# A change to a kernel

A Trainium2 kernel in Tile for eight cores. Each change is traced through the code before it is run; then its result is given, and at the end why.

## The inputs

From the reference program:

~~~python
kernel_name = 'mk_perceiver_d1_seqx_r4_c0166e'
~~~

The reference program's inputs, by name, type and shape, before any split over the cores:

~~~text
x: bfloat16 [8, 64, 256]
ctx_768: bfloat16 [8, 1601, 192]
L0_xattn_Wq: bfloat16 [256, 1024]
L0_xattn_Wk: bfloat16 [192, 1024]
L0_xattn_Wv: bfloat16 [192, 1024]
L0_xattn_Wo: bfloat16 [1024, 256]
L0_xattn_bo: bfloat16 [256]
L0_attn_norm_w: bfloat16 [256]
L0_attn_x_proj_w: bfloat16 [144, 256]
L0_attn_dt_proj_w: bfloat16 [256, 16]
L0_attn_dt_proj_b: bfloat16 [256]
L0_attn_A_log: bfloat16 [256, 64]
L0_attn_D: bfloat16 [256]
L0_attn_out_proj_w: bfloat16 [256, 256]
L0_ffn_weight: bfloat16 [256, 256]
L0_ffn_bias: bfloat16 [256]
~~~

## The kernel

This version passes the check below.

~~~python
import math
from concourse import mybir
BF = mybir.dt.bfloat16
F = mybir.dt.float32
I32 = mybir.dt.int32
ACT = mybir.ActivationFunctionType
OP = mybir.AluOpType
AX = mybir.AxisListType
KT = 13
LAST = 1601 - 12 * 128
nq = 32
PLAN = {"start": "ABA", "un": "CW", "pu": "B", "uta": "C", "pot": "ABA", "ot": "CB", "p1": "CABw", "sq": "C",
        "pv": "W", "f": "AA", "xrd": "BC", "pdt": "BCW", "az": "ABW", "dt": "l", "puu": "W", "u": "raCbc"}
PW = 416
C0 = 16
def input_shard_spec():
    b = ("core_a", "core_b", "hbm")
    return {"x": (b, None, None), "ctx_768": (b, None, None)}
def kernel(tc, ins, outs):
    nc = tc.nc
    V, S, G, T = nc.vector, nc.scalar, nc.gpsimd, nc.tensor
    out = outs[0]
    sb_cm = tc.sbuf_pool(name="sb", bufs=1)
    sb = sb_cm.__enter__()
    ps_cm = tc.psum_pool(name="ps", bufs=1)
    ps = ps_cm.__enter__()
    tiles = {}
    def tl(shape, dt, name):
        if name not in tiles:
            tiles[name] = sb.tile(shape, dt, name=name)
        return tiles[name]
    def pt(shape, dt, name, tag="gen", bufs=3):
        return ps.tile(shape, dt, name=name, tag=tag, bufs=bufs)
    S.preload_act_table_set("natural_log_exp_and_others")
    x_in = tl([65, 256], BF, "x_in")
    ctx = tl([128, 6, PW], BF, "ctx")
    ctxl = tl([LAST, 200], BF, "ctxl")
    wq = tl([128, 2, 1024], BF, "wq")
    wk = tl([96, 2, 1024], BF, "wk")
    wv = tl([96, 2, 1024], BF, "wv")
    wo = tl([128, 8, 256], BF, "wo")
    nw = tl([128, 2], BF, "nw")
    xpd = tl([16, 256], BF, "xpd")
    xbc = tl([128, 256], BF, "xbc")
    dtw = tl([128, 2, 16], BF, "dtw")
    dtb = tl([128, 256], BF, "dtb")
    alog = tl([128, 2, 64], BF, "alog")
    dD = tl([128, 2], BF, "dD")
    opw = tl([128, 2, 256], BF, "opw")
    fw = tl([128, 2, 256], BF, "fw")
    fb = tl([1, 256], BF, "fb")
    idf = tl([128, 128], F, "idf")
    V.memset(idf[:], 0.0)
    G.affine_select(out=idf[:], in_=idf[:], compare_op=OP.not_equal, fill=1.0, base=0,
                    pattern=[[-1, 128]], channel_multiplier=1)
    idb = tl([128, 128], BF, "idb")
    G.tensor_copy(idb[:], idf[:])
    zeros = tl([128, 512], BF, "zeros")
    V.memset(zeros[:], 0.0)
    eps = tl([128, 3], F, "eps")
    V.memset(eps[:, 2:3], -math.log(7.5))
    V.memset(eps[:, 0:1], 1e-5)
    V.memset(eps[:, 1:2], 1e-11)
    V.memset(ctx[:, :, C0 - 1:C0], 1.0)
    V.memset(ctx[:, :, C0 + 384:C0 + 385], 1.0)
    V.memset(ctxl[:, 0:1], 1.0)
    ones1 = tl([1, 64], BF, "ones1")
    V.memset(ones1[:], 1.0)
    onec = tl([128, 1], F, "onec")
    V.memset(onec[:], 1.0)
    V.memset(dtb[:], 0.0)
    ones = tl([128, nq], BF, "ones")
    V.memset(ones[:], 1.0)
    idx = tl([65, 64], BF, "idx")
    V.memset(idx[64:65], 1.0)
    G.tensor_copy(idx[0:64], idf[0:64, 0:64])
    meanb = tl([128, 128], BF, "meanb")
    V.memset(meanb[:], 1.0 / 256)
    def row(nm):
        return ins[nm][:].rearrange("(o d) -> o d", o=1)
    cx = ins["ctx_768"]
    main = cx[0, 0:1536, :].rearrange("(p t) c -> p (t c)", p=128)
    D = nc.sync.dma_start
    D(out=x_in[0:64], in_=ins["x"][0, :, :])
    D(out=wk[:], in_=ins["L0_xattn_Wk"][:, :].rearrange("(k p) f -> p k f", p=96))
    D(out=wq[:], in_=ins["L0_xattn_Wq"][:, :].rearrange("(k p) f -> p k f", p=128))
    for i in range(2):
        D(out=ctx[:, 3 * i:3 * i + 3, C0:C0 + 384],
          in_=main[:, 1152 * i:1152 * i + 1152].rearrange("p (t c) -> p t c", c=384))
    D(out=ctxl[:, 1:193], in_=cx[0, 1536:1601, :])
    D(out=xpd[:], in_=ins["L0_attn_x_proj_w"][0:16, :])
    D(out=xbc[:], in_=ins["L0_attn_x_proj_w"][16:144, :])
    D(out=dtw[:], in_=ins["L0_attn_dt_proj_w"][:, :].rearrange("(k p) r -> p k r", p=128))
    D(out=opw[:], in_=ins["L0_attn_out_proj_w"][:, :].rearrange("(k p) d -> p k d", p=128))
    with nc.allow_non_contiguous_dma(reason="small vectors"):
        D(out=nw[:], in_=ins["L0_attn_norm_w"][:].rearrange("(k p) -> p k", p=128))
        D(out=dD[:], in_=ins["L0_attn_D"][:].rearrange("(k p) -> p k", p=128))
    D(out=wv[:], in_=ins["L0_xattn_Wv"][:, :].rearrange("(k p) f -> p k f", p=96))
    D(out=wo[:], in_=ins["L0_xattn_Wo"][:, :].rearrange("(k p) d -> p k d", p=128))
    D(out=x_in[64:65], in_=row("L0_xattn_bo"))
    D(out=dtb[0:1], in_=row("L0_attn_dt_proj_b"))
    D(out=alog[:], in_=ins["L0_attn_A_log"][:, :].rearrange("(k p) n -> p k n", p=128))
    D(out=fw[:], in_=ins["L0_ffn_weight"][:, :].rearrange("(k p) d -> p k d", p=128))
    D(out=fb[:], in_=row("L0_ffn_bias"))
    def ctx_rows(kt, n, aug):
        if kt == 12:
            return ctxl[0:n, 0:193] if aug else ctxl[0:n, 1:193]
        o = C0 + 192 * (kt % 2)
        if not aug:
            return ctx[0:n, kt // 2, o:o + 192]
        return ctx[0:n, kt // 2, o - 1:o + 192] if kt % 2 == 0 else ctx[0:n, kt // 2, o:o + 193]
    def rows_of(kt):
        return 128 if kt < 12 else LAST
    order = tc.manual_schedule(engines={mybir.EngineType.PE})
    order.__enter__()
    st1 = tl([64, 6], F, "st1")
    V.bn_stats(st1[:], x_in[0:64])
    mv1 = tl([64, 2], F, "mv1")
    V.bn_aggr(mv1[:], st1[:])
    rs1 = tl([64, 1], F, "rs1")
    S.activation(rs1[:], mv1[:, 1:2], ACT.Ln, bias=eps[0:64, 0:1])
    S.activation(rs1[:], rs1[:], ACT.Exp, scale=-0.5)
    xn1 = tl([64, 256], BF, "xn1")
    V.tensor_scalar(xn1[:], x_in[0:64], mv1[:, 0:1], rs1[:], op0=OP.subtract, op1=OP.mult)
    warm = pt([128, 512], F, "warm")
    for _ in range(6):
        T.matmul(warm[:], lhsT=zeros[:, 0:128], rhs=zeros[:], start=True, stop=True)
    px = pt([128, 2, 64], BF, "px")
    for k in range(2):
        T.transpose(px[:, k, :], xn1[:, k * 128:(k + 1) * 128], idb[0:64, 0:64])
    xn1T = tl([128, 2, 64], BF, "xn1T")
    V.tensor_copy(xn1T[:], px[:])
    wkT = tl([128, 8, 192], BF, "wkT")
    for g in range(2):
        pw = pt([128, 4, 192], BF, "pw")
        for i in range(4):
            hp = 4 * g + i
            for k in range(2):
                T.transpose(pw[:, i, k * 96:(k + 1) * 96], wk[:, k, hp * 128:(hp + 1) * 128], idb[0:96, 0:96])
        (S.copy if g else V.tensor_copy)(wkT[:, 4 * g:4 * g + 4, :], pw[:])
    qT = tl([128, 8, 64], BF, "qT")
    for g in range(2):
        pq = pt([128, 4, 64], F, "pq")
        for i in range(4):
            hp = 4 * g + i
            for k in range(2):
                T.matmul(pq[:, i, :], lhsT=wq[:, k, hp * 128:(hp + 1) * 128], rhs=xn1T[:, k, :],
                         start=(i == 0 and k == 0), stop=(k == 1), skip_group_check=True)
        (V.tensor_copy if g else S.copy)(qT[:, 4 * g:4 * g + 4], pq[:])
    ctxT = tl([96, 2, KT * 128], BF, "ctxT")
    def ctx_transpose(k0, k1):
        pc = pt([96, 2, 4, 128], BF, "pc")
        for kt in range(k0, k1):
            n = rows_of(kt)
            for k in range(2):
                T.transpose(pc[:, k, kt - k0, 0:n], ctx_rows(kt, n, False)[:, k * 96:(k + 1) * 96], idb[0:n, 0:n])
        for k in range(2):
            for lo, hi, w in ((k0, min(k1, 12), 128), (max(k0, 12), k1, LAST)):
                if lo < hi:
                    src = pc[:, k, lo - k0:hi - k0, 0:w]
                    dst = ctxT[:, k, lo * 128:lo * 128 + (hi - lo) * w].rearrange("p (a b) -> p a b", b=w)
                    V.tensor_copy(dst, src)
    ctx_transpose(0, 4)
    qt = [tl([96, 2, 2, 8, nq], BF, "qt%d" % i) for i in range(2)]
    later = []
    for k in range(2):
        for h2 in range(2):
            pqt = pt([96, 8, 64], F, "pqt", tag="u", bufs=2) if k else pt([96, 8, 64], F, "pqt")
            r = slice(h2 * 64, h2 * 64 + 64)
            for hp in range(8):
                T.matmul(pqt[:, hp, :], lhsT=wkT[r, hp, k * 96:(k + 1) * 96], rhs=qT[r, hp, :],
                         start=(hp == 0), stop=True, skip_group_check=True)
            (V.tensor_copy if h2 else S.copy)(qt[0][:, k, h2], pqt[:, :, 0:nq])
            later.append((qt[1][:, k, h2], pqt[:, :, nq:2 * nq]))
    def prep_scan_weights():
        nwf = tl([128, 2], F, "nwf")
        G.tensor_copy(nwf[:], nw[:])
        xbcT = tl([128, 2, 192], BF, "xbcT")
        pp = pt([128, 2, 128], BF, "pp")
        for k in range(2):
            T.transpose(pp[:, k, :], xbc[:, k * 128:(k + 1) * 128], idb[:])
        for k in range(2):
            V.tensor_scalar(xbcT[:, k, 0:128], pp[:, k, :], nwf[:, k:k + 1], None, op0=OP.mult)
            G.tensor_copy(xbcT[:, k, 128:192], xbcT[:, k, 64:128])
        yield
        dtwT = tl([16, 256], BF, "dtwT")
        pd = pt([16, 2, 128], BF, "pd")
        for k in range(2):
            T.transpose(pd[:, k, :], dtw[:, k, :], idb[:])
        V.tensor_copy(dtwT[:], pd[:].rearrange("p k d -> p (k d)"))
        yield
        yield
        opwT = tl([128, 2, 256], BF, "opwT")
        po = pt([128, 2, 256], BF, "po")
        for k in range(2):
            for o in range(2):
                T.transpose(po[:, k, o * 128:(o + 1) * 128], opw[:, o, k * 128:(k + 1) * 128], idb[:])
        dDf = tl([128, 2], F, "dDf")
        G.tensor_copy(dDf[:], dD[:])
        for k in range(2):
            V.tensor_scalar(opwT[:, k, :], po[:, k, :], dDf[:, k:k + 1], None, op0=OP.mult)
        opwp = tl([128, 2, 2, 128], BF, "opwp")
        for o in range(2):
            for h in range(2):
                for f in range(2):
                    src = opw[:, o, f * 128:f * 128 + 128].rearrange("p (r h w j) -> p h w r j", r=4, h=2, w=2)[:, h]
                    G.tensor_copy(opwp[:, o, h, f * 64:f * 64 + 64].rearrange("p (w r j) -> p w r j", w=2, r=4), src)
        yield
        yield
        wdl = tl([128, 2, 256], BF, "wdl")
        pl = pt([128, 2, 256], F, "pl")
        for k in range(2):
            T.matmul(pl[:, k, :], lhsT=xpd[:, k * 128:(k + 1) * 128], rhs=dtwT[:], start=True, stop=True,
                     skip_group_check=True)
        for k in range(2):
            V.tensor_scalar(wdl[:, k, :], pl[:, k, :], nwf[:, k:k + 1], None, op0=OP.mult)
        yield
        yield
        opwS = tl([128, 2, 256], BF, "opwS")
        pn = pt([128, 2, 256], BF, "pn")
        for k in range(2):
            for o in range(2):
                T.transpose(pn[:, k, o * 128:(o + 1) * 128], opwp[:, o, k, :], idb[:])
        V.tensor_copy(opwS[:], pn[:])
        sel = tl([128, 2, 2, 4, 8], BF, "sel")
        for c in range(2):
            G.tensor_copy(sel[:, :, c], idf[:].rearrange("p (g x h t) -> p x h g t", x=2, h=2, t=8)[:, 0])
        expA = tl([128, 2, 64], BF, "expA")
        S.activation(expA[:], alog[:], ACT.Exp)
        m16 = tl([128, 16], BF, "m16")
        m8 = tl([128, 8], BF, "m8")
        mrh = tl([128, 8], BF, "mrh")
        mg = tl([128, 8], F, "mg")
        with nc.allow_low_precision(reason="zeros and ones"):
            V.tensor_reduce(m16[:], idf[:].rearrange("p (g j) -> p j g", g=8), axis=AX.X, op=OP.add)
            V.tensor_reduce(m8[:], idf[:].rearrange("p (g j) -> p j g", g=16), axis=AX.X, op=OP.add)
            V.tensor_reduce(mrh[:], idf[:].rearrange("p (g j) -> p g j", g=8), axis=AX.X, op=OP.add)
        V.tensor_reduce(mg[:], idf[:].rearrange("p (h g j) -> p g h j", h=2, g=8), axis=AX.XY, op=OP.add)
        mk1 = tl([128, 16, 34], BF, "mk1")
        mk2 = tl([128, 8, 32], BF, "mk2")
        G.tensor_copy(mk1[:], m16[:].unsqueeze(2).to_broadcast([128, 16, 34]))
        G.tensor_copy(mk2[:], m8[:].unsqueeze(2).to_broadcast([128, 8, 32]))
        expAm = tl([128, 2, 8, 64], BF, "expAm")
        for f in range(2):
            G.tensor_tensor(expAm[:, f], expA[:, f].unsqueeze(1).to_broadcast([128, 8, 64]),
                            mrh[:].unsqueeze(2).to_broadcast([128, 8, 64]), op=OP.mult)
        for i in range(2):
            G.memset(tl([128, 4, 128], BF, "lb%d" % i)[:], 0.0)
            G.memset(tl([128, 4, 153], BF, "cbd%d" % i)[:], 0.0)
            G.memset(tl([128, 128], BF, "u%d" % i)[:], 0.0)
            G.memset(tl([128, 2, 2, 64], BF, "uT%d" % i)[:], 0.0)
            G.memset(tl([128, 2, 2, 64], BF, "xrD%d" % i)[:], 0.0)
            G.memset(tl([128, 2, 34], BF, "dtr%d" % i)[:], 1e36)
    def quantize(src, p, nb, dst, tag):
        am = tl([p, nb], F, "am" + tag)
        V.tensor_reduce(am[:], src, axis=AX.X, op=OP.max, apply_absolute_value=True)
        sc = tl([p, nb], F, "sc" + tag)
        V.tensor_scalar(sc[:], am[:], 1.0 / 7.5, 1e-30, op0=OP.mult, op1=OP.max)
        rc = tl([p, nb], F, "rc" + tag)
        V.reciprocal(rc[:], sc[:])
        v = tl([p, nb, 32], F, "v" + tag)
        V.tensor_tensor(v[:], src, rc[:].unsqueeze(2).to_broadcast([p, nb, 32]), op=OP.mult)
        to_grid(v, p, nb, sc, dst, tag)
    def to_grid(v, p, nb, sc, dst, tag):
        m = tl([p, nb, 32], F, "m" + tag)
        V.tensor_scalar(m[:].bitcast(I32), v[:].bitcast(I32), 0x7F800000, None, op0=OP.bitwise_and)
        V.tensor_scalar(m[:], m[:], 1.0, 1.5 * 2.0 ** 20, op0=OP.max, op1=OP.mult)
        V.scalar_tensor_tensor(v[:], v[:], -(2.0 ** -20), m[:], op0=OP.add, op1=OP.add)
        V.tensor_tensor(v[:], v[:], m[:], op=OP.subtract)
        V.tensor_tensor(dst, v[:], sc[:].unsqueeze(2).to_broadcast([p, nb, 32]), op=OP.mult)
    def prep_centred():
        woc = tl([128, 8, 256], BF, "woc")
        wom = tl([128, 8], F, "wom")
        junk = tl([128, 256], BF, "junk")
        for g in range(8):
            S.activation(junk[:], wo[:, g, :], ACT.Copy, scale=1.0 / 256, accum_out=wom[:, g:g + 1])
        xc = tl([65, 2, 256], BF, "xc")
        xcf = tl([65, 256], F, "xcf")
        xm = tl([65, 1], F, "xm")
        S.activation(junk[0:65], x_in[:], ACT.Copy, scale=1.0 / 256, accum_out=xm[:])
        for g in range(4):
            w = slice(2 * g, 2 * g + 2)
            G.tensor_tensor(woc[:, w, :], wo[:, w, :], wom[:, w].unsqueeze(2).to_broadcast([128, 2, 256]),
                            op=OP.subtract)
        G.tensor_tensor(xcf[:], x_in[:], xm[:].to_broadcast([65, 256]), op=OP.subtract)
        G.tensor_copy(xc[:, 0], xcf[:])
        G.tensor_tensor(xc[:, 1], xcf[:], xc[:, 0], op=OP.subtract)
    def prep_ffn_weights():
        wd = tl([128, 2, 256], BF, "wd")
        quantize(fw[:].rearrange("p k (b e) -> p (k b) e", e=32), 128, 16,
                 wd[:].rearrange("p k (b e) -> p (k b) e", e=32), "w")
        prep_centred()
        for _ in range(9):
            yield
        wdT = tl([128, 2, 256], BF, "wdT")
        po = pt([128, 2, 256], BF, "po")
        for k in range(2):
            for o in range(2):
                T.transpose(po[:, k, o * 128:(o + 1) * 128], wd[:, o, k * 128:(k + 1) * 128], idb[:])
        V.tensor_copy(wdT[:], po[:])
    den = tl([128, 8], F, "den")
    def run(work):
        for _ in work:
            pass
    def new_u():
        return [pt([128, 2, 256], F, "U", tag="u", bufs=2) for _ in range(2)]
    def ucol(kt):
        return slice(1, 194) if kt % 2 else slice(0, 193)
    def attend(i, work=None, first=0, drain=True):
        U = new_u()
        p, work = {}, work or iter(())
        drop = 0 if drain else 1
        def scores(kt):
            n = rows_of(kt)
            if i == 0 and kt == 0:
                for dst, src in later:
                    V.tensor_copy(dst, src)
            if i == 0 and kt in (2, 4, 7):
                ctx_transpose(*{2: (4, 6), 4: (6, 10), 7: (10, 13)}[kt])
            s = pt([128, 512], F, "s", tag="s", bufs=3)
            for k in range(2):
                T.matmul(s[0:n, :], lhsT=ctxT[:, k, kt * 128:kt * 128 + n],
                         rhs=qt[i][:, k].rearrange("p a b q -> p (a b q)"), start=(k == 0), stop=(k == 1))
            p[kt] = sb.tile([128, 512], BF, name="p", bufs=4)
            S.activation(p[kt][0:n, :], s[0:n, :], ACT.Exp, scale=0.125)
        for kt in range(-2, KT):
            if kt + 2 < KT:
                scores(kt + 2)
            if kt < 0:
                continue
            if first <= kt < KT - drop:
                next(work, None)
            n = rows_of(kt)
            for j in range(4):
                T.matmul(U[j // 2][:, j % 2, ucol(kt)], lhsT=p[kt][0:n, j * 128:(j + 1) * 128],
                         rhs=ctx_rows(kt, n, True), start=(kt == 0 and j % 2 == 0), stop=(kt == KT - 1),
                         skip_group_check=True)
            if first <= kt < KT - drop:
                next(work, None)
        if drain:
            run(work)
        return U
    def attend_max(i):
        U = new_u()
        for j in range(4):
            qcols = qt[i][:].rearrange("p k a b q -> p k (a b q)")
            mx = tl([128, 4], F, "rowmax")
            sp = []
            for b in range(4):
                w = min(512, 1601 - 512 * b)
                s = pt([128, 512], F, "smax", tag="gen" if b < 3 else "s", bufs=3)
                for k in range(2):
                    T.matmul(s[:, 0:w], lhsT=qcols[:, k, j * 128:(j + 1) * 128],
                             rhs=ctxT[:, k, 512 * b:512 * b + w], start=(k == 0), stop=(k == 1))
                V.tensor_reduce(mx[:, b:b + 1], s[:, 0:w], axis=AX.X, op=OP.max)
                sp.append(s)
            nm = tl([128, 1], F, "nm")
            V.tensor_reduce(nm[:], mx[:], axis=AX.X, op=OP.max)
            V.tensor_scalar(nm[:], nm[:], -0.125, None, op0=OP.mult)
            pr = tl([128, 1601], BF, "pr")
            for b in range(4):
                w = min(512, 1601 - 512 * b)
                S.activation(pr[:, 512 * b:512 * b + w], sp[b][:, 0:w], ACT.Exp, bias=nm[:], scale=0.125)
            for kt in range(KT):
                n = rows_of(kt)
                pp = pt([128, 128], BF, "pp", tag="s", bufs=3)
                T.transpose(pp[0:n, :], pr[:, kt * 128:kt * 128 + n], idb[:])
                p = tl([128, 128], BF, "pT%d" % (kt % 2))
                V.tensor_copy(p[0:n, :], pp[0:n, :])
                T.matmul(U[j // 2][:, j % 2, ucol(kt)], lhsT=p[0:n, :], rhs=ctx_rows(kt, n, True),
                         start=(kt == 0 and j % 2 == 0), stop=(kt == KT - 1), skip_group_check=True)
        return U
    x1T = tl([128, 2, 2, 2, 64], BF, "x1T")
    lnT = tl([128, 2, 2, 64], BF, "lnT")
    yx = tl([128, 2, 2, 64], BF, "yx")
    mean = tl([128, 128], F, "mean")
    V.memset(mean[:], 1.0 / 256)
    def finish_attention(i, U):
        rows = slice(i * nq, (i + 1) * nq)
        rden = tl([128, 4], F, "rden%d" % i)
        un = [tl([128, 2, 192], BF, "un%d%d" % (i, b)) for b in range(2)]
        for b in range(2):
            dd = den[:, i * 4 + 2 * b:i * 4 + 2 * b + 2]
            V.tensor_reduce(dd, U[b][:, :, 0:194:193], axis=AX.X, op=OP.add)
            V.reciprocal(rden[:, 2 * b:2 * b + 2], dd)
        for jj in range(2):
            V.tensor_scalar(un[0][:, jj, :], U[0][:, jj, 1:193], rden[:, jj:jj + 1], None, op0=OP.mult)
            S.activation(un[1][:, jj, :], U[1][:, jj, 1:193], ACT.Copy, scale=rden[:, 2 + jj:3 + jj])
        yield
        yield "un"
        uT = tl([96, 2, 16, nq], BF, "uTa%d" % i)
        pu = [pt([96, 4, 128], BF, "pu") for _ in range(2)]
        for k in range(2):
            for j in range(4):
                T.transpose(pu[k][:, j, :], un[j // 2][:, j % 2, k * 96:(k + 1) * 96], idb[:])
        yield "pu"
        for k in range(2):
            V.tensor_copy(uT[:, k].rearrange("p h q -> p (h q)"),
                                                   pu[k][:].rearrange("p a b -> p (a b)"))
        yield "uta"
        yield
        yield
        poT = pt([128, 8, nq], F, "poT")
        for k in range(2):
            for hp in range(8):
                for h2 in range(2):
                    h = 2 * hp + h2
                    T.matmul(poT[h2 * 64:h2 * 64 + 64, hp, :], lhsT=wv[:, k, h * 64:(h + 1) * 64],
                             rhs=uT[:, k, h2 * 8 + hp, :], start=(k == 0 and hp == 0), stop=(k == 1),
                             skip_group_check=True)
        oT = tl([128, 8, nq], BF, "oT%d" % i)
        (S.copy if i else V.tensor_copy)(oT[:], poT[:])
        yield "pot"
        yield
        yield
        woc, xc = tiles["woc"], tiles["xc"]
        pc = pt([128, 2, nq], F, "pc")
        for k in range(2):
            for j in range(2):
                T.matmul(pc[:, k, :], lhsT=xc[:, j, k * 128:k * 128 + 128], rhs=idx[:, rows],
                         start=(k + j == 0), stop=False, skip_group_check=True)
        yield "ot"
        for k in range(2):
            for hp in range(8):
                T.matmul(pc[:, k, :], lhsT=woc[:, hp, k * 128:k * 128 + 128], rhs=oT[:, hp, :],
                         start=False, stop=(hp == 7), skip_group_check=True)
        tiles["p1"] = pc, oT
    def rows_out(i, oT):
        rows = slice(i * nq, (i + 1) * nq)
        n = str(i)
        p1 = pt([128, 2, nq], F, "p1")
        for k in range(2):
            T.matmul(p1[:, k, :], lhsT=x_in[:, k * 128:k * 128 + 128], rhs=idx[:, rows],
                     start=(k == 0), stop=False, skip_group_check=True)
        for k in range(2):
            for hp in range(8):
                T.matmul(p1[:, k, :], lhsT=wo[:, hp, k * 128:k * 128 + 128], rhs=oT[:, hp, :],
                         start=False, stop=(hp == 7), skip_group_check=True)
        xs = tl([128, 2, nq], F, "xs" + n)
        S.copy(xs[:], p1[:])
        G.tensor_copy(x1T[:, 0, :, :, rows], xs[:].unsqueeze(2).to_broadcast([128, 2, 2, nq]))
        G.tensor_tensor(x1T[:, 1, :, :, rows], xs[:].unsqueeze(2).to_broadcast([128, 2, 2, nq]),
                        x1T[:, 0, :, :, rows], op=OP.subtract)
    def scan_front(i, p1):
        rows = slice(i * nq, (i + 1) * nq)
        n = str(i)
        pc, oT = p1
        sq = tl([128, 2, nq], BF, "sq" + n)
        S.activation(sq[:], pc[:], ACT.Square)
        c = tl([128, 2, nq], F, "cen" + n)
        S.copy(c[:], pc[:])
        yield "p1"
        yield
        if i == 0:
            rows_out(i, oT)
        yield "sq"
        pv = pt([128, nq], F, "pv")
        for k in range(2):
            T.matmul(pv[:], lhsT=meanb[:], rhs=sq[:, k], start=(k == 0), stop=(k == 1))
        yield "pv"
        f2 = tl([128, nq], F, "f2" + n)
        S.activation(f2[:], pv[:], ACT.Ln, bias=eps[:, 1:2], scale=1.0 + 1e-6)
        S.activation(f2[:], f2[:], ACT.Exp, scale=-0.5)
        f1 = tl([128, nq], F, "f1" + n)
        S.activation(f1[:], pv[:], ACT.Ln, bias=eps[:, 0:1])
        S.activation(f1[:], f1[:], ACT.Exp, scale=-0.5)
        yield
        yield "f"
        xrD = tiles["xrD" + n]
        xrT = xrD[:, :, 0, 0:nq]
        V.tensor_tensor(xrD[:, :, :, 0:nq], c[:].unsqueeze(2).to_broadcast([128, 2, 2, nq]),
                        f2[:].unsqueeze(1).unsqueeze(1).to_broadcast([128, 2, 2, nq]), op=OP.mult)
        xw = tl([128, 2, nq], BF, "xw" + n)
        G.tensor_tensor(xw[:], xrT, nw[:].unsqueeze(2).to_broadcast([128, 2, nq]), op=OP.mult)
        lt = tl([128, 2, nq], BF, "lt" + n)
        G.tensor_tensor(lt[:], c[:], f1[:].unsqueeze(1).to_broadcast([128, 2, nq]), op=OP.mult)
        G.tensor_copy(lnT[:, :, :, rows], lt[:].unsqueeze(2).to_broadcast([128, 2, 2, nq]))
        wdl, xbcT = tiles["wdl"], tiles["xbcT"]
        yield "xrd"
        yield
        yield
        pdt = pt([128, 2, nq], F, "pdt")
        for kk in range(2):
            T.matmul(pdt[:, kk, :], lhsT=dtb[:, kk * 128:(kk + 1) * 128], rhs=ones[:],
                     start=(kk == 0), stop=False, skip_group_check=True)
        for kk in range(2):
            for k in range(2):
                T.matmul(pdt[:, kk, :], lhsT=wdl[:, k, kk * 128:(kk + 1) * 128], rhs=xrT[:, k, :],
                         start=False, stop=(k == 1), skip_group_check=True)
        pbc = pt([128, 128], F, "pbc")
        for k in range(2):
            T.matmul(pbc[:, 0:64], lhsT=xrD[:, k].rearrange("p h t -> p (h t)"), rhs=xbcT[:, k, 0:64],
                     start=(k == 0), stop=(k == 1), skip_group_check=True)
        for k in range(2):
            T.matmul(pbc[:, 64:64 + nq], lhsT=xbcT[:, k, 64:192], rhs=xrT[:, k, :],
                     start=False, stop=(k == 1), skip_group_check=True)
        yield "pdt"
        az = tl([128, 2, nq], F, "az" + n)
        S.activation(az[:], pdt[:], ACT.Abs)
        S.activation(az[:], az[:], ACT.Exp, scale=-1.0)
        S.activation(az[:], az[:], ACT.Ln, bias=1.0)
        yield
        yield "az"
        dt = tl([128, 2, nq], BF, "dt" + n)
        V.scalar_tensor_tensor(dt[:], pdt[:], 0.0, az[:], op0=OP.max, op1=OP.add)
        uT = tiles["uT" + n]
        V.tensor_tensor(uT[:, :, :, 0:nq], dt[:].unsqueeze(2).to_broadcast([128, 2, 2, nq]),
                        xw[:].unsqueeze(2).to_broadcast([128, 2, 2, nq]), op=OP.mult)
        dtr = tiles["dtr" + n]
        o = 1 - i
        V.tensor_copy(dtr[:, :, 1:nq + 1 - o], dt[:, :, o:])
        yield "dt"
        lb, cbd, mg = tiles["lb" + n], tiles["cbd" + n], tiles["mg"]
        bs = tl([128, 64], BF, "bs" + n)
        S.copy(bs[:], pbc[:, 0:64])
        for h in range(2):
            r = slice(h * 64, h * 64 + nq)
            G.tensor_tensor(lb[r, :, h * 64:h * 64 + 64], bs[r].unsqueeze(1).to_broadcast([nq, 4, 64]),
                            mg[r, 0:4].unsqueeze(2).to_broadcast([nq, 4, 64]), op=OP.mult)
        for h in range(2):
            r = slice(h * 64, h * 64 + 64)
            S.copy(cbd[r].rearrange("p g (a b) -> p g a b", b=17)[:, :, 0:8, h * 8],
                   pbc[r, 64:64 + nq].rearrange("p (g t) -> p g t", g=4))
        yield "ut"
        yield
        yield
        pu = pt([128, 2, 128], BF, "puu")
        for h in range(2):
            T.transpose(pu[:, h, :], uT[:, h].rearrange("p h t -> p (h t)"), idb[:])
        yield "puu"
        u = tiles["u" + n]
        for h in range(2):
            r = slice(h * 64, h * 64 + nq)
            (S.copy if h else V.tensor_copy)(
                u[r].rearrange("p (g j) -> p g j", j=16),
                pu[r].rearrange("p f (r h j) -> p (f r) h j", h=2, j=16)[:, :, h, :])
        yield "u"
        yield
        if i:
            rows_out(i, oT)
    def scan(i):
        n = str(i)
        seg = nq + i
        mk1, mk2, expAm = tiles["mk1"], tiles["mk2"], tiles["expAm"]
        dtr, u, lb, cbd = tiles["dtr" + n], tiles["u" + n], tiles["lb" + n], tiles["cbd" + n]
        rows = slice(i * nq, (i + 1) * nq)
        H = tl([128, 128, seg], BF, "H" + n)
        got = []
        def outputs(lo, hi, t0=0, t1=8):
            if not got:
                got.append(pt([128, 128], F, "yR"))
            yR = got[0]
            for t in range(t0, t1):
                for g in range(4):
                    T.matmul(yR[g * 32:g * 32 + 32, lo:hi], lhsT=cbd[:, g, t * 16:t * 16 + 32],
                             rhs=H[:, lo:hi, g * 8 + t + i], start=(t == 0 and lo == 0), stop=(t == 7),
                             skip_group_check=True, tile_position=(0, g * 32))
        b1, b2, es, pbs = {}, {}, {}, {}
        def left(q):
            f, w = q // 2, q % 2
            E = V if q == 0 else G
            if True:
                bd1 = sb.tile([128, 8, 34], BF, name="bd1", bufs=3)
                E.tensor_tensor(bd1[:, :, 0:seg], mk1[:, w * 8:w * 8 + 8, 0:seg],
                                dtr[:, f, 0:seg].unsqueeze(1).to_broadcast([128, 8, seg]), op=OP.mult)
                b1[q] = bd1
        def right(q):
            f, w = q // 2, q % 2
            E = V if q == 0 else G
            if True:
                bd2 = sb.tile([128, 8, 4, 8], BF, name="bd2", bufs=3)
                uv = u[:, f * 64:f * 64 + 64].rearrange("p (r w j) -> p w r j", r=4, w=2)[:, w]
                E.tensor_tensor(bd2[:], mk2[:].rearrange("p t (r j) -> p t r j", r=4),
                                uv.unsqueeze(1).to_broadcast([128, 8, 4, 8]), op=OP.mult)
                b2[q] = bd2
        def decays(c):
            q, r = c // 4, c % 4
            f = q // 2
            if q not in b1:
                left(q)
            pa = pt([128, 8, seg], F, "pa", tag="gen" if tiles["inside"] else "s", bufs=3)
            T.matmul(pa[:], lhsT=expAm[:, f, 2 * r:2 * r + 2, :].rearrange("p h n -> p (h n)"),
                     rhs=b1[q][:, :, 0:seg], start=True, stop=True)
            if r == 2 and q < 3:
                left(q + 1)
                right(q + 1)
            es[c] = sb.tile([128, 8 * seg], BF, name="e", bufs=6)
            S.activation(es[c][:], pa[:].rearrange("p d t -> p (d t)"), ACT.Exp, scale=-1.0)
        def inputs(c):
            q, r = c // 4, c % 4
            d0 = c * 8
            if q not in b2:
                right(q)
            if tiles["inside"] or tiles["early"]:
                pb = pt([128, 8, seg], F, "pb")
            else:
                pb = pt([128, 8, seg], F, "pb", tag="u", bufs=2)
            if i:
                T.matmul(pb[:, :, 0], lhsT=idb[:], rhs=tiles["H0"][:, d0:d0 + 8, nq - 1],
                         start=True, stop=True, skip_group_check=True)
            for g in range(4):
                T.matmul(pb[:, :, i + g * 8:i + g * 8 + 8].rearrange("p d t -> p t d"), lhsT=lb[:, g, :],
                         rhs=b2[q][:, :, r, :], start=(g == 0 and not i), stop=True, skip_group_check=True)
            pbs[c] = pb
        def states(c):
            d0 = c * 8
            pb = pbs.pop(c)
            V.tensor_tensor_scan(H[:, d0:d0 + 8, :].rearrange("p d t -> p (d t)"), es[c][:],
                                 pb[:].rearrange("p d t -> p (d t)"), 0.0, op0=OP.mult, op1=OP.add)
        pos = {"A": 0, "B": 0, "C": 0}
        def do(what):
            c = pos[what]
            if c < 16:
                pos[what] += 1
                {"A": decays, "B": inputs, "C": states}[what](c)
            return c < 16
        tiles["ctl%d" % i] = do, pos, left, right
        if i and tiles["early"]:
            yield
        while pos["C"] < 16:
            if pos["A"] == pos["C"]:
                do("A")
            if tiles["inside"]:
                yield
            if pos["A"] <= pos["C"] + (not tiles["inside"]):
                do("A")
            c = pos["C"]
            if c < 16:
                if pos["B"] == c:
                    do("B")
                do("C")
                if i and c >= 12:
                    outputs(0, 96, 2 * c - 24, 2 * c - 22)
                yield
        if i == 0:
            tiles["done"] = True
            yield
            for t in range(0, 8, 4):
                outputs(0, 128, t, t + 4)
                yield
                yield
        else:
            outputs(96, 128)
            keep_warm(512)
        yS = tl([128, 128], BF, "yS")
        (V.tensor_copy if i else S.copy)(yS[:], got[0][:])
        yield
        pyt = pt([128, 2, 2, nq], F, "pyt", tag="u", bufs=2)
        T.matmul(pyt[:].rearrange("p h c t -> p (h c t)"), lhsT=yS[:],
                 rhs=tiles["sel"][:].rearrange("p h c g t -> p (h c g t)"), start=True, stop=True)
        if i:
            keep_warm(512)
            keep_warm(256)
        yield
        (V.tensor_copy if i else S.copy)(yx[:, :, :, rows], pyt[:])
    mine = tl([64, 256], BF, "mine")
    px = []
    def finish_early():
        p0, p1 = pt([128, 256], F, "px0"), pt([128, 128], F, "px1")
        px[:] = [p0[:], p1[:]]
        for k in range(2):
            for j in range(2):
                T.matmul(px[0][:, k * 128:k * 128 + 128], lhsT=x1T[:, j, k].rearrange("p c q -> p (c q)"), rhs=idb[:],
                         start=(k + j == 0), stop=False, skip_group_check=True)
        yield
        for k in range(2):
            for j in range(2):
                T.matmul(px[1][k * 64:k * 64 + 64, :], lhsT=x1T[:, j, k, 0, :], rhs=idb[:],
                         start=(j == 0), stop=False, skip_group_check=True)
        yield
        yield from terms(tiles["opwT"], lnT, False)
    def terms(w, lhs, stop):
        for k in range(2):
            T.matmul(px[0], lhsT=lhs[:, k].rearrange("p c q -> p (c q)"), rhs=w[:, k], start=False,
                     stop=(stop and k == 1), skip_group_check=True)
        yield
        for k in range(2):
            for c in range(2):
                T.matmul(px[1][c * 64:c * 64 + 64, :], lhsT=lhs[:, k, c, :], rhs=w[:, k, c * 128:(c + 1) * 128],
                         start=False, stop=(stop and k == 1), skip_group_check=True)
    def finish():
        run(terms(tiles["opwS"], yx, True))
        for _ in range(10):
            keep_warm(512)
        st = tl([128, 6], F, "st3")
        V.bn_stats(st[:], px[0])
        mv = tl([128, 2], F, "mv3")
        V.bn_aggr(mv[:], st[:])
        lv = tl([128, 1], F, "lv3")
        rs = tl([128, 2], F, "rs3")
        S.activation(lv[:], mv[:, 1:2], ACT.Ln, bias=eps[:, 0:1])
        S.activation(rs[:, 0:1], lv[:], ACT.Exp, scale=-0.5, bias=eps[:, 2:3])
        S.activation(rs[:, 1:2], lv[:], ACT.Exp, scale=-0.5)
        v = tl([128, 4, 32], F, "vx")
        V.tensor_scalar(v[:].rearrange("p b e -> p (b e)"), px[1], mv[:, 0:1], None, op0=OP.subtract)
        am = tl([128, 4], F, "amx")
        V.tensor_reduce(am[:], v[:], axis=AX.X, op=OP.max, apply_absolute_value=True)
        sc = tl([128, 4], F, "scx")
        V.tensor_scalar(sc[:], am[:], rs[:, 0:1], 1e-30, op0=OP.mult, op1=OP.max)
        rc = tl([128, 4], F, "rcx")
        V.reciprocal(rc[:], sc[:])
        V.scalar_tensor_tensor(v[:], v[:], rs[:, 1:2], rc[:].unsqueeze(2).to_broadcast([128, 4, 32]),
                               op0=OP.mult, op1=OP.mult)
        xd = tl([128, 4, 32], BF, "xd")
        to_grid(v, 128, 4, sc, xd[:], "x")
        pxd = pt([128, 2, 64], BF, "pxd")
        T.transpose(pxd[:].rearrange("p c q -> p (c q)"), xd[:].rearrange("p b e -> p (b e)"), idb[:])
        xdT = tl([128, 2, 64], BF, "xdT")
        V.tensor_copy(xdT[:], pxd[:])
        res = px[0][0:64, :]
        T.matmul(res, lhsT=ones1[:], rhs=fb[:], start=False, stop=False, skip_group_check=True)
        for k in range(2):
            T.matmul(res, lhsT=xdT[:, k, :], rhs=tiles["wdT"][:, k, :], start=False, stop=(k == 1),
                     skip_group_check=True)
        V.tensor_copy(mine[:], res)
    def after_attention(i, U):
        yield from finish_attention(i, U)
        yield from scan_front(i, tiles["p1"])
    def prep():
        yield from prep_scan_weights()
        yield from prep_ffn_weights()
    def paced(work):
        for step in work:
            if step is None:
                yield
    def both(*works):
        for w in works:
            yield from w
    U0 = attend(0, prep(), 2)
    tail = paced(after_attention(0, U0))
    next(tail)
    tiles["inside"], tiles["done"], tiles["early"] = True, False, False
    scan0 = both(tail, scan(0))
    U1 = attend(1, scan0, 1, False)
    tiles["inside"] = False
    order.__exit__(None, None, None)
    def guard():
        okd = tl([128, 8], F, "okd")
        oke = tl([128, 8], F, "oke")
        G.tensor_scalar(okd[:], den[:], 1e-18, None, op0=OP.is_ge)
        G.tensor_scalar(oke[:], den[:], 1e18, None, op0=OP.is_le)
        G.tensor_tensor(okd[:], okd[:], oke[:], op=OP.mult)
        yield
        pok = pt([1, 1], F, "pok", tag="u", bufs=2)
        for j in range(8):
            T.matmul(pok[:], lhsT=okd[:, j:j + 1], rhs=onec[:], start=(j == 0), stop=(j == 7))
        yield
        oki = tl([1, 1], I32, "oki")
        S.copy(oki[:], pok[:])
    def keep_warm(n):
        if "idle" not in tiles:
            tiles["idle"] = pt([128, 512], F, "idle", tag="s", bufs=3)
        T.matmul(tiles["idle"][:, 0:n], lhsT=idb[:], rhs=zeros[:, 0:n], start=True, stop=True)
    def fill(plan):
        do0, do1 = tiles["ctl0"][0], tiles["ctl1"][0]
        for a in plan:
            if a in "wW":
                keep_warm(512 if a == "W" else 256)
            elif a == "l":
                tiles["ctl1"][2](0)
            elif a == "r":
                tiles["ctl1"][3](0)
            else:
                (do0 if a in "ABC" else do1)(a.upper())
    with tc.manual_schedule(engines={mybir.EngineType.PE, mybir.EngineType.DVE, mybir.EngineType.Activation,
                                     mybir.EngineType.Pool}):
        chain = after_attention(1, U1)
        tiles["early"] = True
        scan1 = scan(1)
        next(scan1)
        fill(PLAN["start"])
        for step in chain:
            if step == "un":
                tiles["early"] = False
            fill(PLAN.get(step, ""))
        while tiles["ctl0"][1]["C"] < 16:
            fill("ABCW")
        extra = both(scan0, finish_early(), guard())
        for k in range(1, 16):
            next(scan1)
            if next(extra, extra) is extra:
                keep_warm(256)
        run(extra)
        run(scan1)
    with tc.manual_schedule(engines={mybir.EngineType.PE}):
        finish()
    good = nc.values_load(tiles["oki"][0:1, 0:1], min_val=0, max_val=1024)
    with tc.If(good < 1024, preferred_fallthrough_block=False):
        for i in range(2):
            run(after_attention(i, attend_max(i)))
            run(scan(i))
        run(finish_early())
        finish()
    ps_cm.__exit__(None, None, None)
    every = tl([64, 8, 256], BF, "every")
    with tc.collective(replica_groups=[list(range(8))], shared_outs=[every[:]], sems=1) as cc:
        (recv,) = cc.sems
        cc.remote_dma_broadcast_einops(every[:], mine[:], remote_sem=recv, repeat="R p f -> S p R f")
        cc.wait_inc(recv, 16, acquire=[every[:]])
    nc.sync.dma_start(out=out[:, :, :].rearrange("b q d -> q b d"), in_=every[:])
    sb_cm.__exit__(None, None, None)
~~~

## The check

Each version is built for the chip and then run in the instruction-level simulator with its race detector on. The run must end, and the outputs must be finite and agree with the reference within bounds. A version can fail by a data race, a semaphore race, a deadlock, NaN or inf, wrong values, a read of memory that it has not written, or a refusal by the build. The simulator fills memory that was never written with NaN and refuses most reads of bytes that still belong to an earlier tile. Tile gives a tile its slot at its first write; tiles of one tag take their slots in the order in which the code first writes them, while other ready work may be reordered; a deadlock over slots is found when the kernel is built. The race detector takes semaphore waits and drains, with what follows from them, as order. Queue order serves between TensorE's matmuls and transposes, except in the row-tile case below; on another engine it does not order a compute instruction's write after an earlier compute instruction's read, whatever the distance. It also counts as data races, when nothing orders them, two engines on one PSUM bank and 32-partition quadrant, reads included; two matmuls from different row tiles of one tiling mode into one bank and quadrant; and two Pool instructions in which different Q7 cores both read or both write the same 16 partitions, the cores being counted from each operand's start partition. A wait on an engine's compute instruction covers its earlier compute instructions. Most reads of SBUF or PSUM bytes last written under another tensor's name are refused, padding included.

## Change 1, to the kernel above

~~~diff
--- before.py
+++ after.py
@@ -1,11 +1,25 @@
 import math
+import numpy as np
 from concourse import mybir
+from concourse.dve_op import DveOp
+from concourse.dve_spec import C0 as K0, C1 as K1, C2 as K2, One, Spec, Src0, Src1, maxx
 BF = mybir.dt.bfloat16
 F = mybir.dt.float32
 I32 = mybir.dt.int32
 ACT = mybir.ActivationFunctionType
 OP = mybir.AluOpType
 AX = mybir.AxisListType
+def _e2m3():
+    v = Src0 * Src1
+    step = maxx(v & K2, One) * K0
+    return ((v - K1) + step) - step
+def _e2m3_ref(in0, in1, s0, s1, imm2):
+    f = np.float32
+    v = (in0.astype(f) * np.asarray(in1, f)).astype(f)
+    e = (v.view(np.uint32) & np.uint32(0x7F800000)).view(f)
+    step = np.maximum(e, f(1)) * f(1.5 * 2 ** 20)
+    return ((v - f(2.0 ** -20)) + step) - step
+E2M3 = DveOp("E2M3", Spec(body=_e2m3()), subdim=False, raw_imm2=True, reference=_e2m3_ref)
 KT = 13
 LAST = 1601 - 12 * 128
 nq = 32
@@ -258,31 +272,26 @@
         V.tensor_scalar(sc[:], am[:], 1.0 / 7.5, 1e-30, op0=OP.mult, op1=OP.max)
         rc = tl([p, nb], F, "rc" + tag)
         V.reciprocal(rc[:], sc[:])
+        to_grid(src, rc, p, nb, sc, dst, tag)
+    def to_grid(src, rc, p, nb, sc, dst, tag):
         v = tl([p, nb, 32], F, "v" + tag)
-        V.tensor_tensor(v[:], src, rc[:].unsqueeze(2).to_broadcast([p, nb, 32]), op=OP.mult)
-        to_grid(v, p, nb, sc, dst, tag)
-    def to_grid(v, p, nb, sc, dst, tag):
-        m = tl([p, nb, 32], F, "m" + tag)
-        V.tensor_scalar(m[:].bitcast(I32), v[:].bitcast(I32), 0x7F800000, None, op0=OP.bitwise_and)
-        V.tensor_scalar(m[:], m[:], 1.0, 1.5 * 2.0 ** 20, op0=OP.max, op1=OP.mult)
-        V.scalar_tensor_tensor(v[:], v[:], -(2.0 ** -20), m[:], op0=OP.add, op1=OP.add)
-        V.tensor_tensor(v[:], v[:], m[:], op=OP.subtract)
+        V.custom_op(E2M3, out=v[:], in0=src, in1=rc[:].unsqueeze(2).to_broadcast([p, nb, 32]), s0=1.5 * 2.0 ** 20,
+                    s1=2.0 ** -20, imm2=0x7F800000)
         V.tensor_tensor(dst, v[:], sc[:].unsqueeze(2).to_broadcast([p, nb, 32]), op=OP.mult)
     def prep_centred():
         woc = tl([128, 8, 256], BF, "woc")
-        wom = tl([128, 8], F, "wom")
-        junk = tl([128, 256], BF, "junk")
-        for g in range(8):
-            S.activation(junk[:], wo[:, g, :], ACT.Copy, scale=1.0 / 256, accum_out=wom[:, g:g + 1])
         xc = tl([65, 2, 256], BF, "xc")
         xcf = tl([65, 256], F, "xcf")
-        xm = tl([65, 1], F, "xm")
-        S.activation(junk[0:65], x_in[:], ACT.Copy, scale=1.0 / 256, accum_out=xm[:])
+        wom, xm = tiles["scw"][:, 0:8], tiles["scw"][0:65, 8:9]
+        for g in range(4):
+            V.tensor_reduce(wom[:, 2 * g:2 * g + 2], wo[:, 2 * g:2 * g + 2, :], axis=AX.X, op=OP.add)
+        V.tensor_reduce(xm, x_in[:], axis=AX.X, op=OP.add)
+        V.tensor_scalar(tiles["scw"][:, 0:9], tiles["scw"][:, 0:9], 1.0 / 256, None, op0=OP.mult)
         for g in range(4):
             w = slice(2 * g, 2 * g + 2)
             G.tensor_tensor(woc[:, w, :], wo[:, w, :], wom[:, w].unsqueeze(2).to_broadcast([128, 2, 256]),
                             op=OP.subtract)
-        G.tensor_tensor(xcf[:], x_in[:], xm[:].to_broadcast([65, 256]), op=OP.subtract)
+        G.tensor_tensor(xcf[:], x_in[:], xm.to_broadcast([65, 256]), op=OP.subtract)
         G.tensor_copy(xc[:, 0], xcf[:])
         G.tensor_tensor(xc[:, 1], xcf[:], xc[:, 0], op=OP.subtract)
     def prep_ffn_weights():
@@ -699,10 +708,9 @@
         V.tensor_scalar(sc[:], am[:], rs[:, 0:1], 1e-30, op0=OP.mult, op1=OP.max)
         rc = tl([128, 4], F, "rcx")
         V.reciprocal(rc[:], sc[:])
-        V.scalar_tensor_tensor(v[:], v[:], rs[:, 1:2], rc[:].unsqueeze(2).to_broadcast([128, 4, 32]),
-                               op0=OP.mult, op1=OP.mult)
+        V.tensor_scalar(rc[:], rc[:], rs[:, 1:2], None, op0=OP.mult)
         xd = tl([128, 4, 32], BF, "xd")
-        to_grid(v, 128, 4, sc, xd[:], "x")
+        to_grid(v[:], rc, 128, 4, sc, xd[:], "g")
         pxd = pt([128, 2, 64], BF, "pxd")
         T.transpose(pxd[:].rearrange("p c q -> p (c q)"), xd[:].rearrange("p b e -> p (b e)"), idb[:])
         xdT = tl([128, 2, 64], BF, "xdT")
~~~

### Trace

1. Hunks in order.
- Imports: `numpy`, `DveOp` and the spec names, with `C0 as K0, C1 as K1, C2 as K2`. `E2M3` is built at module level with a body and a numpy reference.
- `quantize`/`to_grid`: the multiply, the mask chain and tile `m+tag` go. One `V.custom_op` writes `v+tag`, and the product with `sc` stays.
- `prep_centred`: tiles `wom`, `junk`, `xm` and nine ScalarE activations go. Four reductions, one reduction of `x_in` and one scaling on VectorE write columns 0 to 8 of `scw`.
- `finish`: the `scalar_tensor_tensor` on `vx` becomes a scaling of `rcx`. `to_grid` reads `vx` and writes `vg`.
- No PSUM tag, bank, hand-written semaphore or collective changes.

2. Does an import shadow a kernel constant? The kernel uses `C0 = 16` for the context offset. The import renames its `C0` to `K0`, so `ctx[:, :, C0 - 1:C0]` still means column 15. `One`, `Spec`, `Src0`, `Src1` and `maxx` collide with no printed name. In `_e2m3_ref` the local `f` and `e` are private. This closes.

3. Does the op fit the engine? The body is: multiply, AND, max, multiply by K0, subtract K1, add step, subtract step. That is seven ALU operations. Two tensor streams (`Src0`, `Src1`) and three scalars (K0, K1, K2) are used, plus the constant `One`. The Trainium skill's page on DVE scalar operands and state gives one program 8 ALU stages, six live delay values, two streams and three scalars. At most `v` and `step` are held together beside the constants, so the budgets hold.
That page says the plain three-pattern `tensor_tensor` layout has no immediates, so a custom op with two streams and immediates needs another layout. Its budget of two streams with three scalars allows the combination. How `custom_op` encodes it is not printed.

4. Is the mask taken as bits? `raw_imm2=True` goes with `imm2=0x7F800000`. Converted to a float, the integer would be 2139095040.0, a different pattern, so the raw flag is what matters. The reference masks `v.view(np.uint32)` with the same constant. Inside the op the product is a 32-bit value with no store and reload, so the mask keeps the exponent field, as the old `bitcast(I32)` line did. How the library lowers `&` is not shown; the declared reference states a bitwise AND.

5. Is the arithmetic the same? Old: `m = max(exponent, 1) * 1.5 * 2**20`, then `(v + -(2**-20)) + m`, then minus `m`. New: `step = maxx(v & K2, One) * K0`, then `((v - K1) + step) - step`, with K0 = 1.5·2^20 and K1 = 2^-20. The order agrees. Example v = 5.3: the exponent part is 4, step is 6291456, fp32 spacing there is 0.5, and the result is 5.5, on both paths. For v = 0.3, max gives 1, step is 1572864, spacing is 0.125, and the result is 0.25. For a negative v the mask drops the sign, so step is still positive. This closes.

6. Operands at the weight call: `src` is `fw` viewed as `[128, 16, 32]`, BF16; `in1` is `rcw` broadcast to `[128, 16, 32]`, F32; output `vw` is `[128, 16, 32]`, F32. All lie in SBUF and start at partition 0, so the hang clause of the VectorE page, which needs two inputs in different quadrants, does not apply. `rc` and `sc` are written before the call by `V.reciprocal` and `V.tensor_scalar`. The op writes all 512 elements per partition, matching the counted-destination rule, before `V.tensor_tensor(dst, v[:], sc...)` reads them.

7. `scw` as scratch: does it exist and is it wide enough? `prep_ffn_weights` calls `quantize(..., 128, 16, ..., "w")` and then `prep_centred()`, so `tiles["scw"]` is a `[128, 16]` F tile. `wom` takes columns 0 to 7 and `xm` column 8 of partitions 0 to 64. Sixteen columns suffice.

8. Is the old content still needed? The last reader of the scales is the product into `wd`, traced before the reductions. Both are VectorE instructions, and queue order alone does not order a write after an earlier read under the check. Tile records the tile access history and derives the write-after-read edge on `scw`, outside any critical section, and generates the semaphores. `quantize` is never called with tag "w" again, and the guarded branch runs `attend_max`, `after_attention`, `scan`, `finish_early` and `finish` only. No later user finds the means in place of scales.

9. The loop `for g in range(4)`: g = 0 reduces `wo[:, 0:2, :]`, `[128, 2, 256]`, into columns 0:2; g = 2 reduces 4:6; g = 3 reduces 6:8. The output is F32, so no low-precision guard is needed. `xm` receives `[65, 1]` from `x_in[:]`, 65 rows, the last coming from the DMA of `L0_xattn_bo`; Tile orders that read after both DMAs.

10. The scaling covers `[:, 0:9]` on 128 partitions. In column 8, partitions 65 to 127 were not reduced. Are they unwritten? No: `quantize` wrote all of `scw`, under that same name, so they hold finite weight scales, get divided by 256, and nobody reads them. Columns 0 to 7 hold sum/256. The old path summed values scaled by 1/256; a power of two only shifts exponents, so the mean is the same up to summation order.

11. Pool readers: `wom[:, w].unsqueeze(2)` slices an access pattern, and `xm.to_broadcast([65, 256])` replaces `xm[:]...` because `xm` already is a pattern. Each reads `scw` after the scaling through a Tile dependency. `junk` has no other printed user. No ScalarE wait was left pointing at a removed instruction, since Tile makes them all.

12. `finish`: `rc` is scaled by `rs[:, 1:2]`, an F32 `[128, 1]` scalar written by ScalarE beforehand. The product becomes `v * (rc * rs)` instead of `(v * rs) * rc`, a rounding difference near one fp32 ulp. `sc` still comes from `am * rs[:, 0:1]`, with 1/7.5 inside through `eps[:, 2:3]`. The magnitudes still meet at 7.5, and the grid value tops out at 7.5 (spacing 0.5).

13. Does tag "g" collide? `to_grid` makes `"v" + "g"` = `vg`. The existing `mg` is the F mask `[128, 8]`; the new `to_grid` no longer makes an `"m" + tag` tile, so `mg` is untouched. `vg` is fresh at `[128, 4, 32]` and distinct from input `vx`, so no overlap arises. `xd` is written from `vg`, then transposed as before.

14. Space falls: `mw` (2 KiB), `junk` and `mx` go and `vg` (512 bytes) comes. PE order and the PSUM tags are untouched. Moving the means to VectorE lengthens that queue early on, but the generators and their first-write order are the same, so no slot cycle follows.

15. Forecast: no fault found. The riskiest new access is the reuse of `scw`, closed by `quantize` having written the full tile and by Tile's edge after `V.tensor_tensor(dst, v[:], sc...)`. What remains is the unseen builder of `custom_op`: a refusal there, or a mismatch in the raw mask. The version is expected to pass.

Verdict before the run: it passes the check (chance of passing: 80 in 100).

### Result

The version was refused by the build.

~~~text
ValueError: custom_op E2M3: op reads CONST_2 (imm2) and in1 (dims Some([[16, 128], [1, 16], [0, 32]])) has ≥2 free dims. STT (2D src1) has no imm2 slot; TTSS (imm2) takes only 1D src1; TT (3D) has no scalars. No layout encodes both. Make in1 contiguous (so it coalesces to 1D) or drop CONST_2 from the op.
~~~

## Why change 1 failed

Another version passed the same check. Against the failing version (the hunks that bear on the fault; 2 others are left out):

~~~diff
--- before.py
+++ after.py
@@ -1,25 +1,11 @@
 import math
-import numpy as np
 from concourse import mybir
-from concourse.dve_op import DveOp
-from concourse.dve_spec import C0 as K0, C1 as K1, C2 as K2, One, Spec, Src0, Src1, maxx
 BF = mybir.dt.bfloat16
 F = mybir.dt.float32
 I32 = mybir.dt.int32
 ACT = mybir.ActivationFunctionType
 OP = mybir.AluOpType
 AX = mybir.AxisListType
-def _e2m3():
-    v = Src0 * Src1
-    step = maxx(v & K2, One) * K0
-    return ((v - K1) + step) - step
-def _e2m3_ref(in0, in1, s0, s1, imm2):
-    f = np.float32
-    v = (in0.astype(f) * np.asarray(in1, f)).astype(f)
-    e = (v.view(np.uint32) & np.uint32(0x7F800000)).view(f)
-    step = np.maximum(e, f(1)) * f(1.5 * 2 ** 20)
-    return ((v - f(2.0 ** -20)) + step) - step
-E2M3 = DveOp("E2M3", Spec(body=_e2m3()), subdim=False, raw_imm2=True, reference=_e2m3_ref)
 KT = 13
 LAST = 1601 - 12 * 128
 nq = 32
@@ -272,11 +258,15 @@
         V.tensor_scalar(sc[:], am[:], 1.0 / 7.5, 1e-30, op0=OP.mult, op1=OP.max)
         rc = tl([p, nb], F, "rc" + tag)
         V.reciprocal(rc[:], sc[:])
-        to_grid(src, rc, p, nb, sc, dst, tag)
-    def to_grid(src, rc, p, nb, sc, dst, tag):
         v = tl([p, nb, 32], F, "v" + tag)
-        V.custom_op(E2M3, out=v[:], in0=src, in1=rc[:].unsqueeze(2).to_broadcast([p, nb, 32]), s0=1.5 * 2.0 ** 20,
-                    s1=2.0 ** -20, imm2=0x7F800000)
+        V.tensor_tensor(v[:], src, rc[:].unsqueeze(2).to_broadcast([p, nb, 32]), op=OP.mult)
+        to_grid(v, p, nb, sc, dst, tag)
+    def to_grid(v, p, nb, sc, dst, tag):
+        m = tl([p, nb, 32], F, "m" + tag)
+        V.tensor_scalar(m[:].bitcast(I32), v[:].bitcast(I32), 0x7F800000, None, op0=OP.bitwise_and)
+        V.tensor_scalar(m[:], m[:], 1.0, 1.5 * 2.0 ** 20, op0=OP.max, op1=OP.mult)
+        V.scalar_tensor_tensor(v[:], v[:], -(2.0 ** -20), m[:], op0=OP.add, op1=OP.add)
+        V.tensor_tensor(v[:], v[:], m[:], op=OP.subtract)
         V.tensor_tensor(dst, v[:], sc[:].unsqueeze(2).to_broadcast([p, nb, 32]), op=OP.mult)
     def prep_centred():
         woc = tl([128, 8, 256], BF, "woc")
~~~

The build refuses the `V.custom_op(E2M3, ...)` call in `to_grid`. The body reads `K2` (the message's `CONST_2`, fed by `imm2=0x7F800000`) and takes `in1=rc[:].unsqueeze(2).to_broadcast([p, nb, 32])`.

For the weight call p is 128 and nb is 16. `rc` is `[128, 16]` F32, so the broadcast pattern is `[16, 128], [1, 16], [0, 32]`, which the message prints. The free dims have steps 1 and 0, so they do not merge and two remain. The message names three layouts: STT takes a 2D second source but has no imm2 slot; TTSS has imm2 but takes only a 1D second source; TT is 3D and has no scalars. The op needs imm2 and a 2D second source together, so no layout encodes it. The printed pattern identifies the call from `quantize`; the later one in `finish`, with `[1, 4], [0, 32]`, would meet the same rule (not run).

The repair removes `E2M3` and restores the `tensor_tensor` multiply and the `bitcast(I32)` mask chain. That is a cure: no instruction needs both any longer. The deciding rule comes from the message; a skill page supports only the part that the three-pattern layout has no immediates.

On a chip. The build refuses this version, so no program exists and nothing reaches a chip.

The trace in hindsight. Step 3 went wrong. It rightly recalled that the three-pattern `tensor_tensor` layout has no immediates, then wrote that "Its budget of two streams with three scalars allows the combination". That budget describes one uOp program, while an instruction layout has its own slots. The step assumed that an encoding existed without counting the dims of `in1`. The printed `unsqueeze(2).to_broadcast([p, nb, 32])` shows free steps 1 and 0, which cannot merge, beside `s0`, `s1` and `imm2`. Step 6 listed that broadcast and checked quadrants, write order and element counts, but not whether its free dims merge. Step 15 did name a refusal in the builder of `custom_op` as the leftover risk, without following it.

Step 14 is right that space falls: `mw` is 16 × 32 F32, 2 KiB, and `vg` offsets `mx` at 512 bytes each; it only leaves out the small tiles `wom` and `xm`, which also go. The message says nothing against the `scw` reuse in steps 7 to 11, and the printed hunks of the repair, which passed, leave it alone.

To carry over. When a fused custom vector op takes two tensor streams plus scalars, count the free dims of the second stream after merging and check that one instruction layout holds them together with every scalar. The program's budget of streams and scalars does not show that such a layout exists.
